# A change to a kernel

A Trainium2 kernel in raw Bass. Each change is traced through the code before it is run; then its result is given, and at the end why.

## The inputs

From the reference program:

~~~python
kernel_name = 'mk_decoder_preln_d2_seqx_r4_66f58d'
~~~

The reference program's inputs, by name, type and shape:

~~~text
x: float32 [8, 512, 256]
ctx_1024: float32 [8, 512, 256]
mask_BxS2_bf1: bool [8, 512]
L0_attn_q_w: float32 [256, 256]
L0_attn_q_b: float32 [256]
L0_attn_k_w: float32 [256, 256]
L0_attn_k_b: float32 [256]
L0_attn_v_w: float32 [256, 256]
L0_attn_v_b: float32 [256]
L0_attn_pk_w: float32 [256, 256]
L0_attn_pk_b: float32 [256]
L0_attn_pv_w: float32 [256, 256]
L0_attn_pv_b: float32 [256]
L0_xattn_W_q: float32 [256, 256]
L0_xattn_W_kv: float32 [256, 512]
L0_xattn_W_c: float32 [256, 256]
L0_ffn_w_gate: float32 [1024, 256]
L0_ffn_w_up: float32 [1024, 256]
L0_ffn_w_down: float32 [256, 1024]
L1_attn_W_qkv: float32 [256, 3072]
L1_attn_W_out: float32 [1024, 256]
L1_xattn_Wq: float32 [256, 256]
L1_xattn_bq: float32 [256]
L1_xattn_Wk: float32 [256, 256]
L1_xattn_bk: float32 [256]
L1_xattn_Wv: float32 [256, 256]
L1_xattn_bv: float32 [256]
L1_xattn_Wo: float32 [256, 256]
L1_xattn_bo: float32 [256]
L1_ffn_router_W: float32 [256, 8]
L1_ffn_router_b: float32 [8]
L1_ffn_W1: float32 [8, 256, 1024]
L1_ffn_b1: float32 [8, 1024]
L1_ffn_W2: float32 [8, 1024, 256]
L1_ffn_b2: float32 [8, 256]
~~~

## The kernel

This version passes the check below. Parts that the changes do not touch are left out, as marked.

~~~python
from contextlib import ExitStack
import numpy as np
import concourse.bass as bass
from concourse import mybir
F32 = mybir.dt.float32
BF16 = mybir.dt.bfloat16
F32R = mybir.dt.float32r
I32 = mybir.dt.int32
U32 = mybir.dt.uint32
U8 = mybir.dt.uint8
ALU = mybir.AluOpType
ACT = mybir.ActivationFunctionType
AX = mybir.AxisListType
P = 128
B, T, C = 8, 512, 256
NT = T // P
KC = C // P
NX = B * NT
H = 16
EPS = 1e-5
MASKED = -1e9
NEG = -1e30
class Loop:
    def __init__(self, sem, per, before=0):
        self.sem, self.per, self.before = sem, per, before
    def credit(self, eng):
        if self.before:
            eng.wait_ge(self.sem, self.before)
        if self.per > self.before:
            eng.sem_inc(self.sem, self.per - self.before)
    def wait(self, eng, it, k):
        if it is not None:
            assert self.per + k > 0
            eng.wait_ge(self.sem, it * self.per + (self.per + k))
        elif k > 0:
            eng.wait_ge(self.sem, k)
class Space:
    def __init__(self, nc, ctx, name):
        self.nc, self.ctx, self.name, self.sems = nc, ctx, name, []
    def sb(self, name, shape, dt=F32):
        return self.ctx.enter_context(self.nc.sbuf_tensor(f"{self.name}_{name}", shape, dt))
    def ps(self, name, shape, dt=F32):
        return self.ctx.enter_context(self.nc.psum_tensor(f"{self.name}_{name}", shape, dt))
    def sem(self, name):
        self.sems.append(self.ctx.enter_context(self.nc.semaphore(f"{self.name}_{name}")))
        return self.sems[-1]
    def clear(self):
        with self.nc.Block() as block:
            @block.sync
# ... lines 50 to 94 stand in the diff
    PER_G = UNITS // GROUPS
    LEAD = 13
    QROWS, MROWS = 3 * D + 1, 3 * D + 3
    NQK = 4
    QK_ORDER = (1, 0, 3, 2)
    SLOTS, BANKS, PTS = 3, 2, 10
    ident = consts["ident"]
    scale = float(D) ** -0.5
# ... lines 103 to 158 left out
        return sorted((st for st in at if st[0] in kinds), key=when)
# ... lines 160 to 175 left out
    bank, emptied, holder, open_value = {}, {}, [None] * BANKS, None
    used, turn_of = [-1] * BANKS, 0
    for n, st in enumerate(pe_steps):
        if st[0] in ("max", "exact"):
# ... lines 180 to 187 left out
    slot, reused, seen = {}, {}, []
    for st in pe_steps:
        if st[0] in ("max", "exact"):
# ... lines 191 to 212 left out
    for st in pe_steps:
# ... lines 214 to 219 left out
    with ExitStack() as ctx:
        s = Space(nc, ctx, name)
        h_tok = x_mem[:, 0:NT, :]
        hT, cT = s.sb("hT", [P, KC, T]), s.sb("cT", [P, 2, KC, T])
# ... lines 224 to 226 left out
        parts = s.sb("parts", [P, NQK, 2, T], F32R)
        qs, ks = s.sb("qs", [P, PAIRS, T], F32R), s.sb("ks", [P, PAIRS, T], F32R)
        ones = s.sb("ones", [2, T], F32R)
        nmax = s.sb("nmax", [P, 2, 4, 2 * NT])
# ... lines 231 to 235 left out
        stats, mv, rstd, half, eps = s.sb("stats", [P, NT, 6]), s.sb("mv", [P, NT, 2]), s.sb("rstd", [P, NT]), s.sb("half", [P, NT]), s.sb("eps", [P, NT])
        minus, shift = s.sb("minus", [P, NT]), s.sb("shift", [P, NT])
# ... lines 238 to 240 left out
        W = s.ps("W", [P, BANKS, 512])
        s_load, s_set, s_pad, s_qmask, s_init = s.sem("load"), s.sem("set"), s.sem("pad"), s.sem("qmask"), s.sem("init")
# ... lines 243 to 246 left out
        s_full, s_act, s_dve = s.sem("full"), s.sem("by_act"), s.sem("by_dve")
        s_guarded, s_maxed, s_scored, s_exped, s_valued = (s.sem(n) for n in ("guarded", "maxed", "scored", "exped", "valued"))
        s_stat, s_root, s_htok, s_high, s_mhi, s_inv = (s.sem(n) for n in ("stat", "root", "htok", "high", "mhi", "inv"))
# ... lines 250 to 266 left out
        def stack_dmas(eng, g, which, r, parts_of, sem):
            qk = g // 2 * 2 + which
            stack = (qs, ks)[which]
            pair = slice(2 * g, 2 * g + 2)
# ... lines 271 to 644 left out
            def _(pe):
                pe_program(pe)
            @block.scalar
            def _(act):
                act_program(act)
            @block.vector
            def _(dve):
                dve_program(dve)
            @block.gpsimd
            def _(pool):
                pool_program(pool)
            @block.sync
            def _(sp):
                sp_program(sp)
        s.clear()
def window_attention(nc, name, x_mem, consts, wq_d, wk_d, wv_d, wo_d, ctx_d, rope, bias_d):
    D, R, PAIRS, GROUPS = 16, 2, H // 2, H // 4
# ... lines 662 to 666 left out
    NQK = 4
    QK_ORDER = (1, 0, 3, 2)
    SLOTS, BANKS, PTS = 2, 4, 8
    ident, ident_bf = consts["ident"], consts["ident_bf"]
    scale = float(D) ** -0.5
# ... lines 672 to 733 left out
        return sorted((st for st in at if st[0] in kinds), key=when)
# ... lines 735 to 751 left out
    bank, emptied, holder, open_value = {}, {}, [None] * BANKS, None
    used, turn_of = [-1] * BANKS, 0
    for n, st in enumerate(pe_steps):
        if st[0] in COVERS + ("max", "exact"):
# ... lines 756 to 763 left out
    slot, reused, seen = {}, {}, []
    for st in pe_steps:
        if st[0] in COVERS:
# ... lines 767 to 789 left out
    for st in pe_steps:
# ... lines 791 to 799 left out
        h_tok = x_mem[:, 0:NT, :]
        hT, cT = s.sb("hT", [P, KC, T]), s.sb("cT", [P, 2, KC, T])
# ... lines 802 to 804 left out
        parts = s.sb("parts", [P, NQK, 2, T], F32R)
        qs, ks = s.sb("qs", [P, PAIRS, T], F32R), s.sb("ks", [P, PAIRS, T], F32R)
        ones = s.sb("ones", [2, T], F32R)
        nmax = s.sb("nmax", [P, 2, 4, 2 * NT])
# ... lines 809 to 813 left out
        stats, mv, rstd, half, eps = s.sb("stats", [P, NT, 6]), s.sb("mv", [P, NT, 2]), s.sb("rstd", [P, NT]), s.sb("half", [P, NT]), s.sb("eps", [P, NT])
        minus, shift = s.sb("minus", [P, NT]), s.sb("shift", [P, NT])
        bqk, bqs = s.sb("bqk", [P, 3 * KC]), s.sb("bqs", [P, KC])
        bvs, bo = s.sb("bvs", [P, KC, P]), s.sb("bo", [P, C])
        band = s.sb("band", [P, 2, 4, 2 * P], BF16)
        band32 = PT[:, 0:2, :, :].rearrange("p h r (i c) -> p h (r i) c", i=2)
        S = s.ps("S", [P, SLOTS, R, 512])
        W = s.ps("W", [P, BANKS, 512])
        s_load, s_set, s_pad, s_ones, s_init = s.sem("load"), s.sem("set"), s.sem("pad"), s.sem("ones"), s.sem("init")
# ... lines 823 to 827 left out
        s_full, s_act, s_dve = s.sem("full"), s.sem("by_act"), s.sem("by_dve")
        s_guarded, s_maxed, s_scored, s_exped, s_valued = (s.sem(n) for n in ("guarded", "maxed", "scored", "exped", "valued"))
        s_stat, s_root, s_htok, s_high, s_mhi, s_inv = (s.sem(n) for n in ("stat", "root", "htok", "high", "mhi", "inv"))
# ... lines 831 to 1258 left out
            def _(pe):
                pe_program(pe)
            @block.scalar
            def _(act):
                act_program(act)
            @block.vector
            def _(dve):
                dve_program(dve)
            @block.gpsimd
            def _(pool):
                pool_program(pool)
            @block.sync
            def _(sp):
                sp_program(sp)
        s.clear()
def self_attention(nc, x_mem, consts, wq_d, wk_d, wv_d, wo_d):
    D = 64
# ... lines 1276 to 1278 left out
    ident = consts["ident"]
    scale = float(D) ** -0.5
    def plan(which):
        steps = []
# ... lines 1283 to 1322 left out
    def drained_by(kind):
        return "act" if kind in ("v", "mt") else "dve"
# ... lines 1325 to 1328 left out
    for kind in ("exact", "max", "av", "sum"):
        counted[kind] = lambda k, kind=kind: k == kind
    class Pass:
        def __init__(self, which, prev=None):
# ... lines 1333 to 1342 left out
    first, last = Pass("first", whole), Pass("last", whole)
    BANKS = 3
    with ExitStack() as ctx:
        s = Space(nc, ctx, "self1")
        h_tok = x_mem[:, 0:NT, :]
# ... lines 1348 to 1352 left out
        nmax = s.sb("nmax", [P, NT, P])
# ... lines 1354 to 1360 left out
        stats, mv, rstd, half, eps = s.sb("stats", [P, NT, 6]), s.sb("mv", [P, NT, 2]), s.sb("rstd", [P, NT]), s.sb("half", [P, NT]), s.sb("eps", [P, NT])
        minus, shift = s.sb("minus", [P, NT]), s.sb("shift", [P, NT])
# ... lines 1363 to 1365 left out
        W = s.ps("W", [P, BANKS, 512])
        s_load, s_set, s_cast, s_low = s.sem("load"), s.sem("set"), s.sem("cast"), s.sem("low")
# ... lines 1368 to 1371 left out
        ring_full = loop("ring_full", "ring")
        drained = {"act": loop("drained_act", "act"), "dve": loop("drained_dve", "dve")}
        split = loop("split", "split")
        scored, exped = loop("scored", "exact"), loop("exped", "exact")
# ... lines 1376 to 1379 left out
        normed, s_stat, rooted = Loop(s.sem("normed"), NT, NT), Loop(s.sem("stat"), 2 * NT, 2 * NT), Loop(s.sem("rooted"), 4, 4)
# ... lines 1381 to 1385 left out
            def _(sp):
                for t, d, sem in zip(raw, (wq_d, wk_d, wv_d), s_weight):
                    sp.dma_start(t, d.rearrange("(k p) n -> p k n", p=P)).then_inc(sem, 16)
                sp.dma_start(wo[:, :, :], wo_d.rearrange("(k p) n -> p k n", p=P)).then_inc(s_load, 16)
            @block.vector
            def _(dve):
                dve.memset(half[:, :], -0.5).then_inc(s_set, 1)
                dve.memset(eps[:, :], EPS).then_inc(s_set, 1)
                dve.memset(minus[:, :], -1.0).then_inc(s_set, 1)
                dve.memset(ones[:, :], 1.0).then_inc(s_set, 1)
                dve.memset(ones_r[:, :].bitcast(F32), 1.0).then_inc(s_set, 1)
                dve.memset(nmax[:, :, :], 0.0).then_inc(s_set, 1)
# ... lines 1398 to 1506 left out
        def scalar_steps(act, b, order):
            for st in order.steps:
# ... lines 1509 to 1516 left out
                if kind == "htok":
# ... lines 1518 to 1522 left out
                    for i in range(NT):
                        act.activation(h_tok[:, i, :], next_x(b, i), ACT.Identity, bias=shift[:, i:i + 1],
                                       scale=rstd[:, i:i + 1]).then_inc(normed.sem, 1)
# ... lines 1526 to 1545 left out
        def vector_steps(dve, b, order):
            n_max = 0
            done = drained["dve"].sem
            for st in order.steps:
# ... lines 1550 to 1584 left out
                elif kind == "out":
                    ring_full.wait(dve, b, order.nth["ring"][st])
                    xt = x_mem[:, bass.ds(b * NT + (NT + n), 1), :].rearrange("p a c -> p (a c)")
                    dve.tensor_tensor(xt, bank_of(order, st)[:, 0:C], xt, ALU.add).then_inc(done, 1)
        def gpsimd_steps(pool, b, order):
            for kind, n, rel in order.steps:
                if kind == "stat":
# ... lines 1592 to 1598 left out
                    pool.tensor_tensor(shift[:, :], shift[:, :], minus[:, :], ALU.mult).then_inc(rooted.sem, 1)
# ... lines 1600 to 1607 left out
        with nc.Block() as block:
            @block.tensor
            def _(pe):
                tensor_steps(pe, None, first)
                for counter in (ring_full, scored, guarded, valued):
                    counter.credit(pe)
                with pe.Fori(0, B - 1) as b:
                    tensor_steps(pe, b, whole)
                tensor_steps(pe, B - 1, last)
            @block.scalar
            def _(act):
                scalar_steps(act, None, first)
                for counter in (drained["act"], split, exped, lifted, normed):
                    counter.credit(act)
                with act.Fori(0, B - 1) as b:
                    scalar_steps(act, b, whole)
                scalar_steps(act, B - 1, last)
            @block.vector
            def _(dve):
                vector_steps(dve, None, first)
                for counter in (drained["dve"], s_stat, maxed, scaled):
                    counter.credit(dve)
                with dve.Fori(0, B - 1) as b:
                    vector_steps(dve, b, whole)
                vector_steps(dve, B - 1, last)
            @block.gpsimd
            def _(pool):
                gpsimd_steps(pool, None, first)
                for counter in (rooted, added):
                    counter.credit(pool)
                with pool.Fori(0, B - 1) as b:
                    gpsimd_steps(pool, b, whole)
# ... lines 1640 to 1663 stand in the diff
            last = max(m for m in range(len(self.before.steps)) if m % self.banks == n)
            self.before.wait_drained(pe, it, self.before.steps[last], -1)
        return self.bank(st)
    def wait_full(self, eng, it, st, iterations=0):
        self.full.wait(eng, it, self.place[st] + 1 + iterations * self.full.per)
    def wait_drained(self, eng, it, st, iterations=0):
        d = self.drained[self.engine(st)]
        d.wait(eng, it, self.nth[st] + iterations * d.per)
LOOKBACK, TOPK, PHRASE = 64, 16, 32
BAND = LOOKBACK + P
GONE = -3e38
def band_attention(nc, x_mem, consts, a):
    ident = consts["ident"]
    scale = float(C) ** -0.5
    def attending(h):
        two = (2 * h, 2 * h + 1)
# ... lines 1680 to 1706 stand in the diff
        pair, epair, nmax = s.sb("pair", [P, NT, 2]), s.sb("epair", [P, NT, 2]), s.sb("nmax", [P, NT])
        E = s.sb("E", [P, NT, BAND])
        Wt = s.sb("Wt", [P, NT, 2 * P])
        WT = s.sb("WT", [P, 2, 2 * P])
        sumb, total, rinv, wphr = s.sb("sumb", [P, NT]), s.sb("total", [P, NT]), s.sb("rinv", [P, NT]), s.sb("wphr", [P, NT])
        stats, mv, rstd = s.sb("stats", [P, NT, 6]), s.sb("mv", [P, NT, 2]), s.sb("rstd", [P, NT])
        half, eps = s.sb("half", [P, NT]), s.sb("eps", [P, NT])
# ... lines 1714 to 1755 stand in the diff
                    if n == 0:
                        ring.wait_drained(pe, b, ("norm", KC - 1), -1)
                    dst = ring.free_bank(pe, b, (kind, n))
                    for c in range(KC):
                        m = pe.matmul(dst, w3[:, c, n * P:(n + 1) * P], hT[:, c, :], start=(c == 0), stop=(c == KC - 1))
                    m.then_inc(ring.full.sem, 1)
                elif kind == "v":
# ... lines 1763 to 1765 left out
                    m.then_inc(ring.full.sem, 1)
                elif kind == "score":
                    if n == 0:
                        ring.wait_drained(pe, b, proj[-1])
                    ready.wait(pe, b, n + 1 - NT)
# ... lines 1771 to 1773 left out
                    m.then_inc(scored.sem, 1)
                elif kind == "norm":
                    dst = ring.free_bank(pe, b, (kind, n))
                    normed.wait(pe, b, NT)
                    for i in range(NT):
                        m = pe.transpose(dst[:, i * P:(i + 1) * P], h_tok[:, i, n * P:(n + 1) * P], ident)
                    m.then_inc(ring.full.sem, 1)
                elif kind == "flip":
                    dst = ring.free_bank(pe, b, (kind, n))
                    weighted.wait(pe, b, n + 1)
                    for k in range(0 if n else 1, 2):
                        m = pe.transpose(dst[:, k * P:(k + 1) * P], Wt[:, n, k * P:(k + 1) * P], ident)
                    m.then_inc(ring.full.sem, 1)
# ... lines 1787 to 1792 stand in the diff
                                  start=(k == first), stop=(k == 1))
                    for k in range(first, 2):
                        m = pe.matmul(dst[:, C:2 * C], phraseT[:, k, :], vv[:, n - 1 + k, C:2 * C],
                                      start=(k == first), stop=(k == 1))
                    m.then_inc(ring.full.sem, 1)
        def scalar_steps(act, b, order, ring):
            for st in order:
                kind, n = st
                if kind == "exp":
                    ready.wait(act, b, n + 1 - NT)
                    act.activation(E[:, n, :], Sm[:, n, :], ACT.Exp, bias=nmax[:, n:n + 1]).then_inc(exped.sem, 1)
                    act.activation(epair[:, n, :], pair[:, n, :], ACT.Exp, bias=nmax[:, n:n + 1]).then_inc(exped.sem, 1)
# ... lines 1805 to 1807 left out
                src, done = ring.bank(st), ring.drained["act"].sem
                if kind == "proj":
                    which, c = n // KC, n % KC
                    if which == 0:
                        act.activation(qT[:, c, :], src, ACT.Identity, bias=b3s[:, c:c + 1], scale=scale).then_inc(done, 1)
                    else:
                        act.activation(kk[:, c, which - 1, LOOKBACK:], src, ACT.Identity, bias=b3[:, n:n + 1]).then_inc(done, 1)
# ... lines 1815 to 1822 stand in the diff
                n_done[0] += 1
                ins.then_inc(stepped.sem, 1)
            def stepped_through(before_search=False):
# ... lines 1826 to 1833 stand in the diff
                    step(dve.tensor_tensor(Sm[:, i, :], S[:, i, 0:BAND], bias[:, 0 if i == 0 else 1, :], ALU.add))
                    for t, at in enumerate((shift, phrase)):
                        step(dve.tensor_tensor_reduce(junk[:, 2 * (i % 2) + t, :], S[:, i, t * BAND:(t + 1) * BAND], at[:, :], 1.0, 0.0,
                                                      ALU.mult, ALU.add, pair[:, i, t:t + 1]))
                stepped_through(True)
# ... lines 1839 to 1846 left out
                dve.sem_inc(ready.sem, len(two))
# ... lines 1848 to 1853 left out
            def weigh(two):
# ... lines 1855 to 1859 left out
                for i in two:
                    dve.scalar_tensor_tensor(out=Wt[:, i, P - LOOKBACK:], in0=shift[:, :], scalar=epair[:, i, 0:1], in1=E[:, i, :],
                                             op0=ALU.mult, op1=ALU.add).then_inc(weighted.sem, 1)
# ... lines 1863 to 1867 left out
                if two[0] == 0:
                    step(dve.tensor_scalar(rinv[:, 0:1], rinv[:, 0:1], after_first[:, :], None, ALU.mult))
                    stepped_through()
                for i in two:
                    step(dve.tensor_scalar(wphr[:, i:i + 1], epair[:, i, 1:2], rinv[:, i:i + 1], None, ALU.mult))
                stepped_through()
# ... lines 1874 to 1881 stand in the diff
                        dve.bn_aggr(mv[:, i, :], stats[:, i, :]).then_inc(s_stat.sem, 1)
                elif kind == "htok":
# ... lines 1884 to 1890 stand in the diff
                elif kind == "weigh":
                    weigh((2 * n, 2 * n + 1))
# ... lines 1893 to 1942 stand in the diff
FC = INNER // P
def ternary_ffn(nc, x_mem, consts, a):
    ident_bf = consts["ident_bf"]
    HALVES = 2
    order = []
# ... lines 1948 to 1954 left out
    ending = [("raise", NT - 1), ("turn_p", NT - 2), ("quant", NT - 1), ("down", NT - 2), ("turn_p", NT - 1), ("down", NT - 1)]
    ring_steps = [st for st in order if st[0] in ("turn_x", "turn_p", "down")]
    def drained_by(kind, n):
        return "dve" if kind == "down" else "act"
    with ExitStack() as ctx:
# ... lines 1960 to 1965 left out
        h_tok = s.sb("h_tok", [P, NT, C])
# ... lines 1967 to 1975 left out
        stats, mv, rstd = s.sb("stats", [P, NT, 6]), s.sb("mv", [P, NT, 2]), s.sb("rstd", [P, NT])
        half, eps = s.sb("half", [P, NT]), s.sb("eps", [P, NT])
        GU = s.ps("GU", [P, 2, 2, 512])
        W = s.ps("W", [P, 4, 512])
        s_load, s_set, s_fence = s.sem("load"), s.sem("set"), s.sem("fence")
        s_sum, s_tot, s_q = s.sem("sum"), s.sem("tot"), s.sem("q")
        ring = Ring(s, W, 4, ring_steps, drained_by)
# ... lines 1983 to 1989 left out
        s_stat = Loop(s.sem("stat"), 2 * NT)
        rooted = Loop(s.sem("rooted"), 2)
        stepped = Loop(s.sem("stepped"), 5 * NT + 5)
# ... lines 1993 to 2018 left out
        s_first, s_p1, s_p2, s_p3 = s.sem("first"), s.sem("first_root"), s.sem("first_q"), s.sem("first_turned")
        with nc.Block() as block:
            @block.sync
            def _(sp):
                for n in names:
                    k = KC if n != "down" else FC
                    sp.dma_start(w[n][:, :].rearrange("p (k n) -> p k n", k=k),
                                 a[f"L0_ffn_w_{n}T"].rearrange("(k p) n -> p k n", p=P)).then_inc(s_load, 16)
# ... lines 2027 to 2065 left out
            def _(pool):
                pool.wait_ge(s_set, 2)
                pool.wait_ge(s_first, 2 * NT)
                pool.tensor_tensor(rstd[:, :], mv[:, :, 1], eps[:, :], ALU.add).then_inc(s_p1, 1)
                pool.wait_ge(s_p1, 1)
                pool.tensor_tensor(rstd[:, :], rstd[:, :], half[:, :], ALU.pow).then_inc(s_p1, 1)
            @block.tensor
            def _(pe):
                pe.wait_ge(s_p2, 1)
                turn_x(pe, s_p3)
                pe.wait_ge(s_set, 4)
                pe.wait_ge(s_sum, 3)
                pe.matmul(W[:, 0, 0:3], ones[:, :], part[:, :], start=True, stop=True).then_inc(s_tot, 1)
            @block.scalar
            def _(act):
                act.wait_ge(s_p3, 1)
                act.copy(hqT[:, :, :].rearrange("p c t -> p (c t)"), W[:, ring.place[("turn_x", 0)] % 4, :].bitcast(BF16)).then_inc(s_p3, 1)
# ... lines 2083 to 2142 left out
            def next_tile(i):
                return x_mem[:, bass.ds(b * NT + (2 * NT + i), 1), :].rearrange("p a c -> p (a c)")
# ... lines 2145 to 2191 left out
            def _(pe):
                for sem in (ring.full, gated):
                    sem.credit(pe)
                with pe.Fori(0, B) as b:
                    tensor_steps(pe, b, order)
                tensor_steps(pe, B, ending)
            @block.scalar
            def _(act):
                for sem in (ring.drained["act"], silued, raised):
                    sem.credit(act)
                with act.Fori(0, B) as b:
                    scalar_steps(act, b, order)
                scalar_steps(act, B, ending)
            @block.vector
            def _(dve):
                for sem in (ring.drained["dve"], multiplied, scaled, quantised, x_quantised, s_stat, stepped, refreshed):
                    sem.credit(dve)
                with dve.Fori(0, B) as b:
                    vector_steps(dve, b, order)
                vector_steps(dve, B, ending)
            @block.gpsimd
            def _(pool):
                rooted.credit(pool)
                with pool.Fori(0, B) as b:
                    s_stat.wait(pool, b, 2 * NT)
                    pool.tensor_tensor(rstd[:, :], mv[:, :, 1], eps[:, :], ALU.add).then_inc(rooted.sem, 1)
                    rooted.wait(pool, b, 1)
                    pool.tensor_tensor(rstd[:, :], rstd[:, :], half[:, :], ALU.pow).then_inc(rooted.sem, 1)
# ... lines 2220 to 2237 left out
def route(nc, x_all, consts, a, sorted_rows, W2, b1T, b2B, owner, s_w, s_bias):
    ident = consts["ident"]
    E = EXPERTS
# ... lines 2241 to 2246 left out
        hT = s.sb("hT", [P, 2, C])
# ... lines 2248 to 2253 left out
        cnt, tiles, start, end = s.sb("cnt", [P, E]), s.sb("tiles", [P, E]), s.sb("start", [P, 2, E]), s.sb("end", [P, E])
        over, own = s.sb("over", [P, SLOTS + AHEAD, E]), s.sb("own", [P, SLOTS + AHEAD])
        stats = consts["spare"][:, 3 * NX * E:3 * NX * E + NX * 6].rearrange("p (t s) -> p t s", s=6)
        mv, rstd = s.sb("mv", [P, NX, 2]), s.sb("rstd", [P, NX])
        half = s.sb("half", [P, NX])
        tr = s.ps("tr", [P, 2, 512])
# ... lines 2260 to 2262 left out
        s_load, s_set, s_stat, s_mv, s_root, s_h = (s.sem(n) for n in ("load", "set", "stat", "mv", "root", "h"))
        s_tr, s_hT, s_lg, s_lgd = (s.sem(n) for n in ("tr", "hT", "lg", "lgd"))
# ... lines 2265 to 2409 left out
def experts(nc, s, consts, a, sorted_rows, out, W2, b1T, b2B, owner, s_w, s_bias):
    DEEP = 3
    assert SLOTS % DEEP == 0 and AHEAD >= 2
    ident = consts["ident"]
# ... lines 2414 to 2422 left out
    s_turned, s_moved, s_first, s_act, s_dve, s_second, s_y = (s.sem(n) for n in ("turned", "moved", "first", "by_act", "by_dve", "second", "y"))
# ... lines 2424 to 2450 left out
        def _(sp):
            for n in range(DEEP):
                sp.dma_start(xs[:, n, :], tiles[n, :, 0:C]).then_inc(s_loaded[n], 16)
                load_w1(sp, n, expert_of(sp, n))
            for n in range(DEEP):
                sp.dma_start(rest[:, n, :], tiles[n, :, C:ROW]).then_inc(s_rest[n], 16)
        @block.tensor
        def _(pe):
            pe.wait_ge(s_loaded[0], 16)
            turn(pe, 0)
            pe.wait_ge(s_moved, 1)
            pe.wait_ge(s_w1[0], 16)
            first_product(pe, 0)
            pe.wait_ge(s_loaded[1], 16)
            turn(pe, 1)
# ... lines 2466 to 2476 left out
        def _(dve):
            e = expert_of(dve, 0)
            dve.wait_ge(s_bias, 32)
            dve.wait_ge(s_first, 1)
            relu_by_dve(dve, 0, e)
            dve.sem_inc(s_y, 1)
        @block.gpsimd
        def _(pool):
            pool.sem_inc(s_freed, DEEP)
    with nc.Block() as block:
# ... lines 2487 to 2504 left out
        def _(act):
            with act.Fori(0, SLOTS // DEEP) as t:
                for j in range(DEEP):
                    e_next = expert_of(act, t * DEEP + (j + 1))
                    act.wait_ge(s_first, t * DEEP + (j + 2))
                    relu_by_act(act, j + 1, e_next)
                    act.wait_ge(s_turned, t * DEEP + (j + 3))
                    copy_x(act)
# ... lines 2513 to 2527 left out
        def _(pool):
            for n in range(SLOTS):
                pool.wait_ge(s_y, n + 2)
                pool.indirect_dma_start(out=out, out_offset=bass.IndirectOffsetOnAxis(ap=rest[:, n % DEEP, TOKEN - C:TOKEN - C + 1].bitcast(I32), axis=0),
                                        in_=y[:, n % DEEP, :], in_offset=None, bounds_check=B * T - 1, oob_is_err=False).then_inc(s_stored, 16)
                pool.wait_ge(s_stored, 16 * (n + 1))
                pool.sem_inc(s_freed, 1)
# ... lines 2535 to 2551 left out
def build(nc, a, outs, phases=("band", "cross0", "ffn", "self", "cross1", "moe")):
    with ExitStack() as ctx:
        s = Space(nc, ctx, "all")
        x_mem = s.sb("x", [P, NT + NX + NT, C])
        x_all = x_mem[:, NT:, :]
        ident, ident_bf = s.sb("ident", [P, P]), s.sb("ident_bf", [P, P], BF16)
        s_x, s_c, s_id = s.sem("x"), s.sem("c"), s.sem("ident")
        consts = {"ident": ident[:, :], "ident_bf": ident_bf[:, :], "window_band": a["window_band"], "lows_d": a["lows"],
                  "x_loaded": s_x, "spare": x_mem[:, 0:NT, :].rearrange("p n c -> p (n c)")}
        with nc.Block() as block:
# ... lines 2562 to 2573 stand in the diff
                dve.memset(x_mem[:, NT + NX:, :], 0.0).then_inc(s_c, 1)
                dve.wait_ge(s_id, 16)
                dve.tensor_copy(ident_bf[:, :], ident[:, :]).then_inc(s_c, 1)
                dve.wait_ge(s_c, 3)
        if "band" in phases:
            band_attention(nc, x_mem, consts, a)
# ... lines 2580 to 2588 left out
                             a["ctx_T"], (a["cos1"], a["sin1"], a["turn1"]),
                             (a["L1_xattn_bqkv"], a["L1_xattn_bo"]))
        if "moe" in phases:
            mixture(nc, x_all, consts, a, outs)
        else:
            with nc.Block() as block:
# ... lines 2595 to 2601 stand in the diff
    d = np.arange(P) % 32 // 2
    w = f(1.0) / f(10000.0) ** (np.arange(1, D + 1, 2, dtype=f) / f(D))
    ang = np.arange(1, T + 1, dtype=f)[None, :] * w[(d // 2)][:, None]
    sign0 = np.where(d % 2 == 0, -1.0, 1.0)[:, None]
    cos0, sin0 = np.cos(ang).astype(f), (np.sin(ang) * sign0).astype(f)
    turn0 = np.zeros((P, P), f)
    turn0[np.arange(P) ^ 2, np.arange(P)] = 1
    half = D // 2
# ... lines 2610 to 2617 left out
def spread_order():
    D = C // H
# ... lines 2620 to 2649 left out
    c["slot_no"] = np.broadcast_to(np.arange(SLOTS + AHEAD, dtype=f), (P, SLOTS + AHEAD)).copy()
    return c
def laid_out(inputs):
    a = {k: np.asarray(v) for k, v in inputs.items()}
    m = shape_constants()
# ... lines 2655 to 2663 stand in the diff
    for n in ("gate", "up", "down"):
        m[f"L0_ffn_w_{n}T"] = a[f"L0_ffn_w_{n}"].T
    qkv = a["L1_attn_W_qkv"].reshape(C, -1, 3)
    for n, name in enumerate("qkv"):
        m[f"L1_attn_W_{name}"] = qkv[:, :, n]
    m["L1_attn_W_out"] = a["L1_attn_W_out"]
    for n in "qkvo":
        order = spread if n in "qk" else slice(None)
# ... lines 2672 to 2678 left out
def program(nc, arrays, phases=None):
# ... lines 2680 to 2690 left out
~~~

## The check

Each version is built for the chip and then run in the instruction-level simulator with its race detector on. The run must end, and the outputs must be finite and agree with the reference within bounds. A version can fail by a data race, a semaphore race, a deadlock, NaN or inf, wrong values, a read of memory that it has not written, or a refusal by the build. The simulator fills memory that was never written with NaN and refuses most reads of bytes that still belong to an earlier tile.

## Change 1, to the kernel above

~~~diff
--- before.py
+++ after.py
@@ -50,45 +50,6 @@
             def _(sp):
                 for sem in self.sems:
                     sp.sem_clear(sem)
-def first_norm(nc, name, x_all, ident, h_tok, hT, tr):
-    with ExitStack() as ctx:
-        s = Space(nc, ctx, name + "_first")
-        stats, mv, rstd = s.sb("stats", [P, NT, 6]), s.sb("mv", [P, NT, 2]), s.sb("rstd", [P, NT])
-        half = s.sb("half", [P, NT])
-        s_stats, s_mv, s_pool, s_h, s_tr, s_ev = (s.sem(n) for n in ("stats", "mv", "pool", "h", "tr", "ev"))
-        with nc.Block() as block:
-            @block.vector
-            def _(dve):
-                for i in range(NT):
-                    dve.bn_stats(stats[:, i, :], x_all[:, i, :]).then_inc(s_stats, 1)
-                dve.wait_ge(s_stats, NT)
-                for i in range(NT):
-                    dve.bn_aggr(mv[:, i, :], stats[:, i, :]).then_inc(s_mv, 1)
-                dve.wait_ge(s_tr, 2)
-                dve.tensor_copy(hT[:, 1, :], tr[:, 1, :]).then_inc(s_ev, 1)
-            @block.gpsimd
-            def _(pool):
-                pool.memset(half[:, :], -0.5).then_inc(s_pool, 1)
-                pool.wait_ge(s_mv, NT)
-                pool.tensor_scalar(rstd[:, :], mv[:, :, 1], EPS, None, ALU.add).then_inc(s_pool, 1)
-                pool.wait_ge(s_pool, 2)
-                pool.tensor_tensor(rstd[:, :], rstd[:, :], half[:, :], ALU.pow).then_inc(s_pool, 1)
-                pool.wait_ge(s_pool, 3)
-                for i in range(NT):
-                    pool.tensor_scalar(h_tok[:, i, :], x_all[:, i, :], mv[:, i, 0:1], rstd[:, i:i + 1],
-                                       ALU.subtract, ALU.mult).then_inc(s_h, 1)
-            @block.tensor
-            def _(pe):
-                pe.wait_ge(s_h, NT)
-                for c in range(KC):
-                    for i in range(NT):
-                        t = pe.transpose(tr[:, c, i * P:(i + 1) * P], h_tok[:, i, c * P:(c + 1) * P], ident)
-                    t.then_inc(s_tr, 1)
-            @block.scalar
-            def _(act):
-                act.wait_ge(s_tr, 1)
-                act.copy(hT[:, 0, :], tr[:, 0, :]).then_inc(s_ev, 1)
-        s.clear()
 def spread_attention(nc, name, x_mem, consts, wq_d, wk_d, wv_d, wo_d, ctx_d, rope, mask_d):
     D, R, PAIRS, GROUPS = 16, 2, H // 2, H // 4
     UNITS = PAIRS * NT
@@ -1640,24 +1601,34 @@
                 gpsimd_steps(pool, B - 1, last)
         s.clear()
 class Ring:
-    def __init__(self, s, tensor, banks, steps, drained_by, before=None):
+    def __init__(self, s, tensor, banks, steps, drained_by, before=None, start=(), banks_of=None):
         self.tensor, self.banks, self.steps = tensor, banks, steps
         self.before = before or self
         self.who = [drained_by(*st) for st in steps]
         self.place = {st: n for n, st in enumerate(steps)}
+        self.banks_of = banks_of
         self.engines = sorted(set(self.who))
         self.nth, seen = {}, {e: 0 for e in self.engines}
         for st, e in zip(steps, self.who):
             seen[e] += 1
             self.nth[st] = seen[e]
-        self.full = before.full if before else Loop(s.sem("ring_full"), len(steps))
-        self.drained = before.drained if before else {e: Loop(s.sem("drained_" + e), seen[e]) for e in self.engines}
+        started = {e: sum(drained_by(*st) == e for st in start) for e in self.engines}
+        shared = before or banks_of
+        self.full = shared.full if shared else Loop(s.sem("ring_full"), len(steps), len(start))
+        self.drained = shared.drained if shared else {e: Loop(s.sem("drained_" + e), seen[e], started[e]) for e in self.engines}
     def engine(self, st):
         return self.who[self.place[st]]
+    def bank_no(self, st):
+        return (self.banks_of or self).place[st] % self.banks
     def bank(self, st):
-        return self.tensor[:, self.place[st] % self.banks, :]
+        return self.tensor[:, self.bank_no(st), :]
     def free_bank(self, pe, it, st):
         n = self.place[st]
+        if self.banks_of:
+            users = [t for t in self.steps[:n] if self.bank_no(t) == self.bank_no(st)]
+            if users:
+                self.wait_drained(pe, it, users[-1])
+            return self.bank(st)
         if n >= self.banks:
             self.wait_drained(pe, it, self.steps[n - self.banks])
         else:
@@ -1680,27 +1651,30 @@
         return ([("exp", n) for n in two] + [("weigh", h)], [("flip", n) for n in two], [("out", n) for n in two])
     (weigh0, flip0, out0), (weigh1, flip1, out1) = attending(0), attending(1)
     proj = [("proj", n) for n in range(3 * KC)]
-    order = proj[:2] + weigh0 + [("stat", 0)] + proj[2:4] + flip0 + proj[4:5] + out0 + weigh1 + [("htok", 0)]
-    order += flip1 + proj[5:] + out1 + [("score", i) for i in range(NT)]
-    order += [("v", 0), ("choose", 0)] + [("v", i) for i in range(1, NT)] + [("choose", 1)]
-    order += [("norm", c) for c in range(KC)]
-    ending = weigh0 + flip0 + out0 + weigh1 + flip1 + out1
+    scores, values = [("score", i) for i in range(NT)], [("v", i) for i in range(NT)]
+    turned = [("norm", c) for c in range(KC)]
+    order = proj[:2] + weigh0 + proj[2:4] + weigh1 + proj[4:] + [("stat", 0)] + flip0 + out0 + [("htok", 0)] + flip1 + out1
+    order += scores[:2] + [("choose", 0)] + values + turned + scores[2:] + [("choose", 1)]
+    starting = [st for st in order if st[0] in ("stat", "htok", "proj", "score", "choose", "v", "norm")]
+    ending = weigh0 + weigh1 + flip0 + out0 + flip1 + out1
     def in_ring(steps):
         return [st for st in steps if st[0] in ("proj", "flip", "out", "v", "norm")]
     def drained_by(kind, n):
-        return "act" if kind in ("proj", "flip", "norm") else "dve"
+        return "dve" if kind == "out" else "act"
     with ExitStack() as ctx:
         s = Space(nc, ctx, "band")
         w3 = s.sb("w3", [P, KC, 3 * C])
         wvv = s.sb("wvv", [P, KC, 2 * C])
         b3, b3s, bvv = s.sb("b3", [P, 3 * KC]), s.sb("b3s", [P, KC]), s.sb("bvv", [P, 2 * C])
+        table = s.sb("table", [P, 4 * BAND + 2 * P + 1])
         h_tok, hT = s.sb("h_tok", [P, NT, C]), s.sb("hT", [P, KC, T])
         qT = s.sb("qT", [P, KC, T])
         kk = s.sb("kk", [P, KC, 2, LOOKBACK + T])
         vv = s.sb("vv", [P, NT, 2 * C])
-        bias, shift, phrase = s.sb("bias", [P, 2, BAND]), s.sb("shift", [P, BAND]), s.sb("phrase", [P, BAND])
-        phraseT = s.sb("phraseT", [P, 2, P])
-        after_first = s.sb("after_first", [P, 1])
+        bias = table[:, 0:2 * BAND].rearrange("p (n k) -> p n k", n=2)
+        shift, phrase = table[:, 2 * BAND:3 * BAND], table[:, 3 * BAND:4 * BAND]
+        phraseT = table[:, 4 * BAND:4 * BAND + 2 * P].rearrange("p (n k) -> p n k", n=2)
+        after_first = table[:, 4 * BAND + 2 * P:]
         junk = s.sb("junk", [P, 4, BAND])
         Sm, taken8, taken16 = s.sb("Sm", [P, NT, BAND]), s.sb("taken8", [P, 2, BAND]), s.sb("taken16", [P, NT, BAND])
         best8, next8 = s.sb("best8", [P, NT, 8]), s.sb("next8", [P, NT, 8])
@@ -1714,42 +1688,69 @@
         S = s.ps("S", [P, NT, 512])
         W = s.ps("W", [P, 4, 512])
         s_load, s_set, s_fence, s_b3s = s.sem("load"), s.sem("set"), s.sem("fence"), s.sem("b3s")
-        ring = Ring(s, W, 4, in_ring(order), drained_by)
+        s_stat0, s_root0, s_h0, s_turn0 = (s.sem(n) for n in ("stat0", "root0", "h0", "turn0"))
+        ring = Ring(s, W, 4, in_ring(order), drained_by, start=in_ring(starting))
+        first_ring = Ring(s, W, 4, in_ring(starting), drained_by, banks_of=ring)
         last_ring = Ring(s, W, 4, in_ring(ending), drained_by, ring)
-        scored = Loop(s.sem("scored"), NT)
-        ready = Loop(s.sem("ready"), NT)
+        scored = Loop(s.sem("scored"), NT, NT)
+        ready = Loop(s.sem("ready"), NT, NT)
         exped = Loop(s.sem("exped"), 2 * NT)
         weighted = Loop(s.sem("weighted"), NT)
-        s_stat = Loop(s.sem("stat"), 2 * NT)
-        rooted, normed = Loop(s.sem("rooted"), 2), Loop(s.sem("normed"), NT)
-        stepped = Loop(s.sem("stepped"), NT * 12 + NT // 2 + 1)
-        N_LOADS = 18
+        biased = Loop(s.sem("biased"), NT, NT)
+        s_stat = Loop(s.sem("stat"), 2 * NT, 2 * NT)
+        rooted, normed = Loop(s.sem("rooted"), 2, 2), Loop(s.sem("normed"), NT, NT)
+        CHOOSE = 16
+        stepped = Loop(s.sem("stepped"), NT * 12 + NT // 2 + 1, 2 * CHOOSE)
+        s_x = [s.sem(f"x_rest{n}") for n in range(2)]
+        N_LOADS = 5
         with nc.Block() as block:
             @block.sync
             def _(sp):
-                loads = [(w3[:, :, n * C:(n + 1) * C], a[f"L0_attn_{w}_wT"].rearrange("(k p) n -> p k n", p=P))
-                         for n, w in enumerate(("q", "k", "pk"))]
-                loads += [(wvv[:, :, n * C:(n + 1) * C], a[f"L0_attn_{w}_wT"].rearrange("(k p) n -> p k n", p=P))
-                          for n, w in enumerate(("v", "pv"))]
-                loads += [(b3[:, n * KC + c:n * KC + c + 1], a[f"L0_attn_{w}_b"][c * P:(c + 1) * P].unsqueeze(1))
-                          for n, w in enumerate(("q", "k", "pk")) for c in range(KC)]
-                loads += [(bvv[:, n * C:(n + 1) * C], a[f"L0_attn_{w}_b"].unsqueeze(0).partition_broadcast(P))
-                          for n, w in enumerate(("v", "pv"))]
-                loads += [(bias[:, :, :], a["band_bias"]), (shift[:, :], a["band_shift"]), (phrase[:, :], a["phrase"]),
-                          (phraseT[:, :, :], a["phrase_T"]), (after_first[:, :], a["after_first"])]
-                assert len(loads) == N_LOADS, len(loads)
-                for dst, src in loads:
+                for dst, src in ((w3[:, :, :], a["L0_attn_w3"].rearrange("(k p) n -> p k n", p=P)), (b3[:, :], a["L0_attn_b3"]),
+                                 (table[:, :], a["band_table"]), (wvv[:, :, :], a["L0_attn_wvv"].rearrange("(k p) n -> p k n", p=P)),
+                                 (bvv[:, :], a["L0_attn_bvv"].unsqueeze(0).partition_broadcast(P))):
                     sp.dma_start(dst, src).then_inc(s_load, 16)
+                for n in range(1, B):
+                    sp.dma_start(x_mem[:, NT + n * NT:NT + (n + 1) * NT, :],
+                                 a["x"][n * T:(n + 1) * T, :].rearrange("(n p) c -> p n c", p=P)).then_inc(s_x[n > 1], 16)
             @block.vector
             def _(dve):
-                dve.memset(half[:, :], -0.5).then_inc(s_set, 1)
-                dve.memset(eps[:, :], EPS).then_inc(s_set, 1)
+                dve.wait_ge(consts["x_loaded"], 16)
+                for i in range(NT):
+                    dve.bn_stats(stats[:, i, :], x_mem[:, NT + i, :]).then_inc(s_stat0, 1)
+                dve.wait_ge(s_stat0, NT)
+                for i in range(NT):
+                    dve.bn_aggr(mv[:, i, :], stats[:, i, :]).then_inc(s_stat0, 1)
                 dve.memset(kk[:, :, :, 0:LOOKBACK], 0.0).then_inc(s_set, 1)
                 dve.memset(Wt[:, :, 0:P - LOOKBACK], 0.0).then_inc(s_set, 1)
-                for t in (Sm, taken16, pair, vv):
-                    dve.memset(t[:, :, :], 0.0).then_inc(s_set, 1)
-                dve.memset(nmax[:, :], 0.0).then_inc(s_set, 1)
-        first_norm(nc, "band", x_mem[:, NT:, :], ident, h_tok, hT, W)
+                dve.wait_ge(s_root0, 4)
+                for i in range(NT):
+                    dve.tensor_scalar(h_tok[:, i, :], x_mem[:, NT + i, :], mv[:, i, 0:1], rstd[:, i:i + 1],
+                                      ALU.subtract, ALU.mult).then_inc(s_h0, 1)
+                dve.wait_ge(s_turn0, 2)
+                dve.tensor_copy(hT[:, 1, :], W[:, 1, :]).then_inc(s_set, 1)
+            @block.gpsimd
+            def _(pool):
+                pool.memset(half[:, :], -0.5).then_inc(s_root0, 1)
+                pool.memset(eps[:, :], EPS).then_inc(s_root0, 1)
+                pool.wait_ge(s_root0, 2)
+                pool.wait_ge(s_stat0, 2 * NT)
+                pool.tensor_tensor(rstd[:, :], mv[:, :, 1], eps[:, :], ALU.add).then_inc(s_root0, 1)
+                pool.wait_ge(s_root0, 3)
+                pool.tensor_tensor(rstd[:, :], rstd[:, :], half[:, :], ALU.pow).then_inc(s_root0, 1)
+            @block.tensor
+            def _(pe):
+                pe.wait_ge(s_h0, NT)
+                for c in range(KC):
+                    for i in range(NT):
+                        m = pe.transpose(W[:, c, i * P:(i + 1) * P], h_tok[:, i, c * P:(c + 1) * P], ident)
+                    m.then_inc(s_turn0, 1)
+            @block.scalar
+            def _(act):
+                act.wait_ge(s_turn0, 1)
+                act.copy(hT[:, 0, :], W[:, 0, :]).then_inc(s_b3s, 1)
+                act.wait_ge(s_load, 16 * N_LOADS)
+                act.activation(b3s[:, :], b3[:, 0:KC], ACT.Identity, scale=scale).then_inc(s_b3s, 1)
         def tensor_steps(pe, b, order, ring):
             for kind, n in order:
                 if kind == "proj":
@@ -1787,6 +1788,7 @@
                 elif kind == "out":
                     dst = ring.free_bank(pe, b, (kind, n))
                     ring.wait_drained(pe, b, ("flip", n))
+                    biased.wait(pe, b, n + 1 - NT)
                     first = 0 if n else 1
                     for k in range(first, 2):
                         pe.matmul(dst[:, 0:C], WT[:, n % 2, k * P:(k + 1) * P], vv[:, n - 1 + k, 0:C],
@@ -1815,8 +1817,14 @@
                 elif kind == "flip":
                     first = 0 if n else P
                     act.copy(WT[:, n % 2, first:], src[:, first:2 * P]).then_inc(done, 1)
+                elif kind == "v":
+                    act.copy(vv[:, n, :], src).then_inc(done, 1)
                 elif kind == "norm":
                     act.copy(hT[:, n, :], src).then_inc(done, 1)
+        def tile_of(b, n, ahead):
+            if b is None:
+                return x_mem[:, (1 + ahead) * NT + n, :]
+            return x_mem[:, bass.ds(b * NT + ((2 + ahead) * NT + n), 1), :].rearrange("p a c -> p (a c)")
         def vector_steps(dve, b, order, ring):
             n_done = [0]
             def step(ins):
@@ -1826,8 +1834,6 @@
                 stepped.wait(dve, b, n_done[0])
                 if before_search:
                     dve.sem_inc(s_fence, 1)
-            def next_tile(i):
-                return x_mem[:, bass.ds(b * NT + (2 * NT + i), 1), :].rearrange("p a c -> p (a c)")
             def choose(two):
                 for i in two:
                     scored.wait(dve, b, i + 1)
@@ -1874,8 +1880,9 @@
             for st in order:
                 kind, n = st
                 if kind == "stat":
+                    normed.wait(dve, b, 0)
                     for i in range(NT):
-                        dve.bn_stats(stats[:, i, :], next_tile(i)).then_inc(s_stat.sem, 1)
+                        dve.bn_stats(stats[:, i, :], tile_of(b, i, 1)).then_inc(s_stat.sem, 1)
                     s_stat.wait(dve, b, NT)
                     dve.sem_inc(s_fence, 1)
                     for i in range(NT):
@@ -1884,7 +1891,7 @@
                     rooted.wait(dve, b, 2)
                     ring.wait_full(dve, b, ("norm", KC - 1), -1)
                     for i in range(NT):
-                        dve.tensor_scalar(h_tok[:, i, :], next_tile(i), mv[:, i, 0:1], rstd[:, i:i + 1],
+                        dve.tensor_scalar(h_tok[:, i, :], tile_of(b, i, 1), mv[:, i, 0:1], rstd[:, i:i + 1],
                                           ALU.subtract, ALU.mult).then_inc(normed.sem, 1)
                 elif kind == "choose":
                     choose((2 * n, 2 * n + 1))
@@ -1893,50 +1900,59 @@
                 elif kind == "out":
                     ring.wait_full(dve, b, st)
                     src, done = ring.bank(st), ring.drained["dve"].sem
-                    xt = x_mem[:, bass.ds(b * NT + n, 1), :].rearrange("p a c -> p (a c)")
+                    xt = tile_of(b, n, -1)
                     step(dve.scalar_tensor_tensor(out=xt, in0=src[:, 0:C], scalar=rinv[:, n:n + 1], in1=xt, op0=ALU.mult, op1=ALU.add))
                     stepped_through()
                     dve.scalar_tensor_tensor(out=xt, in0=src[:, C:2 * C], scalar=wphr[:, n:n + 1], in1=xt, op0=ALU.mult, op1=ALU.add).then_inc(done, 1)
+            assert order is ending or n_done[0] == (2 * CHOOSE if order is starting else stepped.per), n_done
+        def gpsimd_steps(pool, b, order, ring):
+            for kind, n in order:
+                if kind == "stat":
+                    s_stat.wait(pool, b, 2 * NT)
+                    normed.wait(pool, b, 0)
+                    pool.tensor_tensor(rstd[:, :], mv[:, :, 1], eps[:, :], ALU.add).then_inc(rooted.sem, 1)
+                    rooted.wait(pool, b, 1)
+                    pool.tensor_tensor(rstd[:, :], rstd[:, :], half[:, :], ALU.pow).then_inc(rooted.sem, 1)
                 elif kind == "v":
-                    ring.wait_full(dve, b, st)
-                    dve.tensor_tensor(vv[:, n, :], ring.bank(st), bvv[:, :], ALU.add).then_inc(ring.drained["dve"].sem, 1)
-            assert order is ending or n_done[0] == stepped.per, n_done
+                    ring.wait_drained(pool, b, (kind, n))
+                    pool.tensor_tensor(vv[:, n, :], vv[:, n, :], bvv[:, :], ALU.add).then_inc(biased.sem, 1)
         with nc.Block() as block:
             @block.tensor
             def _(pe):
+                pe.wait_ge(s_load, 16 * N_LOADS)
+                tensor_steps(pe, None, starting, first_ring)
                 for sem in (ring.full, scored):
                     sem.credit(pe)
-                pe.wait_ge(s_load, 16 * N_LOADS)
-                with pe.Fori(0, B) as b:
+                with pe.Fori(0, B - 1) as b:
                     tensor_steps(pe, b, order, ring)
-                tensor_steps(pe, B, ending, last_ring)
+                tensor_steps(pe, B - 1, ending, last_ring)
             @block.scalar
             def _(act):
+                act.wait_ge(s_b3s, 2)
+                scalar_steps(act, None, starting, first_ring)
                 for sem in (ring.drained["act"], exped):
                     sem.credit(act)
-                act.wait_ge(s_load, 16 * N_LOADS)
-                act.activation(b3s[:, :], b3[:, 0:KC], ACT.Identity, scale=scale).then_inc(s_b3s, 1)
-                act.wait_ge(s_b3s, 1)
-                with act.Fori(0, B) as b:
+                with act.Fori(0, B - 1) as b:
                     scalar_steps(act, b, order, ring)
-                scalar_steps(act, B, ending, last_ring)
+                scalar_steps(act, B - 1, ending, last_ring)
             @block.vector
             def _(dve):
+                dve.wait_ge(s_load, 16 * N_LOADS)
+                dve.wait_ge(s_x[0], 16)
+                vector_steps(dve, None, starting, first_ring)
                 for sem in (ring.drained["dve"], ready, weighted, s_stat, normed, stepped):
                     sem.credit(dve)
-                dve.wait_ge(s_load, 16 * N_LOADS)
-                dve.wait_ge(consts["x_loaded"], 32)
-                with dve.Fori(0, B) as b:
+                dve.wait_ge(s_x[1], 16 * (B - 2))
+                with dve.Fori(0, B - 1) as b:
                     vector_steps(dve, b, order, ring)
-                vector_steps(dve, B, ending, last_ring)
+                vector_steps(dve, B - 1, ending, last_ring)
             @block.gpsimd
             def _(pool):
-                rooted.credit(pool)
-                with pool.Fori(0, B) as b:
-                    s_stat.wait(pool, b, 2 * NT)
-                    pool.tensor_tensor(rstd[:, :], mv[:, :, 1], eps[:, :], ALU.add).then_inc(rooted.sem, 1)
-                    rooted.wait(pool, b, 1)
-                    pool.tensor_tensor(rstd[:, :], rstd[:, :], half[:, :], ALU.pow).then_inc(rooted.sem, 1)
+                gpsimd_steps(pool, None, starting, first_ring)
+                for sem in (rooted, biased):
+                    sem.credit(pool)
+                with pool.Fori(0, B - 1) as b:
+                    gpsimd_steps(pool, b, order, ring)
         s.clear()
 ROUND = 1.5 * 2.0 ** 23
 INNER = 1024
@@ -2562,12 +2578,11 @@
             @block.sync
             def _(sp):
                 sp.dma_start(ident[:, :], a["ident"]).then_inc(s_id, 16)
-                for n, (first, end) in enumerate(((0, NT), (NT, NX))):
-                    sp.dma_start(x_all[:, first:end, :], a["x"][first * P:end * P, :].rearrange("(n p) c -> p n c", p=P)).then_inc(s_x, 16)
-                    if n == 0:
-                        sp.wait_ge(s_x, 16)
+                for n in range(1 if "band" in phases else B):
+                    sp.dma_start(x_all[:, n * NT:(n + 1) * NT, :],
+                                 a["x"][n * T:(n + 1) * T, :].rearrange("(n p) c -> p n c", p=P)).then_inc(s_x, 16)
                 if "band" not in phases:
-                    sp.wait_ge(s_x, 32)
+                    sp.wait_ge(s_x, 16 * B)
             @block.vector
             def _(dve):
                 dve.memset(x_mem[:, 0:NT, :], 0.0).then_inc(s_c, 1)
@@ -2595,7 +2610,7 @@
                 @block.sync
                 def _(sp):
                     sp.dma_start(outs.rearrange("(n p) c -> p n c", p=P), x_all[:, 0:NX, :]).then_inc(s_x, 16)
-                    sp.wait_ge(s_x, 48)
+                    sp.wait_ge(s_x, 16 * ((1 if "band" in phases else B) + 1))
 def rotation_tables():
     D = C // H
     f = np.float32
@@ -2655,9 +2670,12 @@
     m["x"] = a["x"].reshape(B * T, C)
     m["ctx_T"] = a["ctx_1024"].transpose(0, 2, 1)
     m["mask"] = a["mask_BxS2_bf1"].view(np.uint8)
-    for n in ("q", "k", "v", "pk", "pv"):
-        m[f"L0_attn_{n}_wT"] = a[f"L0_attn_{n}_w"].T
-        m[f"L0_attn_{n}_b"] = a[f"L0_attn_{n}_b"]
+    m["L0_attn_w3"] = np.concatenate([a[f"L0_attn_{n}_w"].T for n in ("q", "k", "pk")], 1)
+    m["L0_attn_wvv"] = np.concatenate([a[f"L0_attn_{n}_w"].T for n in ("v", "pv")], 1)
+    m["L0_attn_b3"] = np.concatenate([a[f"L0_attn_{n}_b"].reshape(KC, P) for n in ("q", "k", "pk")]).T
+    m["L0_attn_bvv"] = np.concatenate([a[f"L0_attn_{n}_b"] for n in ("v", "pv")])
+    parts = [m.pop(n).reshape(P, -1) for n in ("band_bias", "band_shift", "phrase", "phrase_T", "after_first")]
+    m["band_table"] = np.concatenate(parts, 1)
     spread = spread_order()
     m["L0_xattn_W_q"], m["L0_xattn_W_c"] = a["L0_xattn_W_q"][:, spread], a["L0_xattn_W_c"]
     m["L0_xattn_W_k"], m["L0_xattn_W_v"] = a["L0_xattn_W_kv"][:, :C][:, spread], a["L0_xattn_W_kv"][:, C:]
~~~

### Trace

1. The diff, in order.
- `first_norm` is deleted, with its stats, `half` and six semaphores.
- `Ring` gains `start` and `banks_of`, affecting `full`, `drained`, `bank_no` and `free_bank`.
- `order`, `starting` and `ending` are rebuilt, and `drained_by` sends only "out" to DVE.
- `table` replaces five constant tensors. `Loop` objects get `before` values, `biased` and `s_x` are new, and loads go from 18 to 5.
- The first block computes tile 0's norm. The memsets of `Sm`, `taken16`, `pair`, `vv` and `nmax` are gone.
- PE "out" waits on `biased`, ACT copies `vv`, and `tile_of` replaces `next_tile`.
- The main block runs `starting`, B-1 loop trips, then `ending`. The x DMAs move, and `laid_out` concatenates the weights.

2. Ring places in `order`: proj0-5 are 0-5, flip0,1 are 6,7, out0,1 are 8,9, flip2,3 are 10,11, out2,3 are 12,13, v0-3 are 14-17, norm0,1 are 18,19. That is 20 steps, a multiple of 4, so `n - banks` stays consistent over trips. ACT drains 6+4+4+2 = 16 a trip and DVE drains 4. `starting` has 12 ring steps, all drained by ACT.

3. Do the credits line up? `full` is `Loop(20, before 12)`: PE waits for 12 and adds 8, giving 20. `drained["act"]` waits for 12 and adds 4, giving 16. `drained["dve"]` adds 4. In trip 0, proj0 waits for norm1 at iteration -1: 0+16+16-16 = 16, reached only after the credit, hence after all 12 starting drains. Trip 3 waits for 64. The ending, with b=7, waits for v2 of trip 6 as 7*16+13 = 125, and the total by then is 128. Its first "flip" drain is 129. The counts agree.

4. Can a starting wait be met by the credit instead of its own step? ACT's `full` waits are at most 12, and PE credits only after `full` is 12. PE's starting waits on `drained` are at most 8 and pool's at most 10, and ACT credits only after 12. The `Loop.credit` line `eng.wait_ge(self.sem, self.before)` closes this.

5. Starting banks come from `ring.place`: proj 0,1,2,3,0,1; v0-3 are 2,3,0,1; norm0,1 are 2,3. `free_bank` picks the last earlier user: proj4 waits proj0, v0 waits proj2, v1 proj3, v2 proj4, v3 proj5, norm0 v0, norm1 v1. Bank 0 and bank 1 were read in the first block by ACT and DVE. Are those reads over? The removed code had `hT[:, 1, :]` written by DVE with `s_ev` that nobody waited on before the next block's projections, so the passing version needs the block end to join engines. That join also covers the `kk` and `Wt` memsets and `hT[:, 1, :]`.

6. First block: does each read follow its write? DVE waits `x_loaded` 16, the single DMA of tile 0. `s_stat0` reaches 4, then 8. Pool waits `s_root0` 2 after its two memsets, adds (3), waits 3, then pow (4), which honours the Trainium skill's GPSIMD warning that consecutive Pool instructions are no barrier. DVE waits 4 before `h_tok`, PE waits `s_h0` 4, ACT reads bank 0 after `s_turn0` 1 while PE writes bank 1, and DVE reads bank 1 after 2. Different banks may be accessed together, as the skill's PSUM page states. `s_b3s` counts to 2 and ACT waits for 2.

7. Loads: five DMAs on `s_load`, full total 80 waited for, so no partial count is trusted. ACT waits for it in the first block. Does pool read `bvv` unguarded? Its add waits for ACT's drain of v, and ACT passed the 80 wait before that. Covered.

8. x tiles: tile 1 is on `s_x[0]`, waited at 16. Tiles 2-7 are six DMAs on `s_x[1]`, waited at 16*6 = 96. `tile_of(None, i, 1)` is index 8+i, tile 1. In trip b it is 4b+12+i, tile b+2; trip 6 gives 36-39, inside 40, the zeroed pad. "out" uses 4b+4+n, tile b; the ending reaches 32-35, tile 7. The final store waits 32 on `s_x`, which gets 16+16.

9. Were the removed memsets needed? Before, trip 0 consumed zeros. Now `starting` runs choose0 and choose1 and v0-3 on tile 0, so `Sm`, `pair`, `nmax` and `vv` get real contents before exp and out. Exp waits `ready` 4b+n+1, and all four are raised in `starting`. flip0 and out0 use only k=1, whose bytes are written. The remaining lines of choose are left out; the printed ones write `Sm` and `pair` before search.

10. `vv` has three accessors. ACT copies v_n after `full`; pool waits `wait_drained(pool, b, (kind, n))` and adds in place; PE out n waits `biased` at 4b+n+1, covering `vv[n-1]` and `vv[n]`. ACT's next overwrite follows `full` of a v that PE issues after out3, which itself waited for 4b+4. The Trainium skill says matmuls complete in program order, so that overwrite follows the reads. At the ending, waits are 29-32 and the total is 4+28 = 32.

11. Does splitting the scores expose `qT`, `kk` or `S`? score2,3 now follow norm on PE, but read `qT` and `kk`, not `hT`. ACT next writes those after `full` of the following trip's proj, later in PE order. Score n waits `ready` 4b+n+1 before rewriting bank n of S. choose0 reads banks 0,1 while PE writes 2,3. S takes 4 banks and W takes 4, all 8.

12. Deadlock in a loop trip. DVE: weigh0, weigh1, stat, out0,1, htok, out2,3, choose0, choose1. v2 waits out2's drain and v3 out3's, both before choose. norm waits htok, which waits pool's `rooted` and last trip's norm `full`. choose1 waits score2,3, which wait norm. out0 waits last trip's `biased`. Pool does stat before v. No edge returns. In `starting`, stat and htok need only tile 1 and pool, so norm is reached.

13. Is `rstd` or `stats` overwritten too early? Both stat branches wait `normed` at 4b+4, that is, the prior htok done. In `starting`, k=0 gives no wait, and the block join covers it. WT: flip2 follows out0 on PE, so ACT's rewrite of `WT[:, 0]` follows its read. `rinv` and `wphr` use per-tile columns in the printed lines.

14. Step count: `CHOOSE` 16 per half is asserted. With 12 per tile and 3 extra, choose 8, out 1, wphr 1 leaves 2 per tile for weigh, plus 2 reciprocals and `after_first`: 51, consistent. Some of those lines are left out.

15. Operands: `table` has 768+256+1 = 1025 columns, and the concatenation gives 384+192+192+256+1. `b3` is (6,P) transposed, column n*KC+c. `w3` and `wvv` column order matches the slices. All operands start at partition 0, and pool touches only SBUF.

16. The ACT filter before `src, done = ...` is left out. If it names kinds, v would be skipped; nothing printed shows that. Other callers of `first_norm` are likewise unseen.

17. No fault was found. The riskiest new access is PE's read of `vv` after an ACT copy and a pool add, closed by `biased.wait(pe, b, n + 1 - NT)`; the bank map in `starting` is closed by the `banks_of` branch. Forecast: the version passes, with the residual risk in the unseen lines.

Verdict before the run: it passes the check (chance of passing: 86 in 100).

### Result

The version passed the check. It also gave the right result on a Trainium2 chip.

## Why change 1 passed

A near version failed with a semaphore race:

~~~text
SemaphoreRace: SP (I-82) increments semaphore 100:all_x from 16 to 32 and is not ordered after DVE (I-92)'s wait for it >= 16, which can be met by SP (I-53) (incremented it to 16) and also by this update: on hardware the wait may pass after either.
~~~

From that version to this one (the hunks that bear on the fault; 4 others are left out):

~~~diff
--- before.py
+++ after.py
@@ -1702,5 +1702,5 @@
         CHOOSE = 16
         stepped = Loop(s.sem("stepped"), NT * 12 + NT // 2 + 1, 2 * CHOOSE)
-        s_x = consts["x_loaded"]
+        s_x = [s.sem(f"x_rest{n}") for n in range(2)]
         N_LOADS = 5
         with nc.Block() as block:
@@ -1713,8 +1713,8 @@
                 for n in range(1, B):
                     sp.dma_start(x_mem[:, NT + n * NT:NT + (n + 1) * NT, :],
-                                 a["x"][n * T:(n + 1) * T, :].rearrange("(n p) c -> p n c", p=P)).then_inc(s_x, 16)
+                                 a["x"][n * T:(n + 1) * T, :].rearrange("(n p) c -> p n c", p=P)).then_inc(s_x[n > 1], 16)
             @block.vector
             def _(dve):
-                dve.wait_ge(s_x, 16)
+                dve.wait_ge(consts["x_loaded"], 16)
                 for i in range(NT):
                     dve.bn_stats(stats[:, i, :], x_mem[:, NT + i, :]).then_inc(s_stat0, 1)
@@ -1938,9 +1939,9 @@
             def _(dve):
                 dve.wait_ge(s_load, 16 * N_LOADS)
-                dve.wait_ge(s_x, 32)
+                dve.wait_ge(s_x[0], 16)
                 vector_steps(dve, None, starting, first_ring)
-                for sem in (ring.drained["dve"], ready, weighted, s_stat, stepped):
+                for sem in (ring.drained["dve"], ready, weighted, s_stat, normed, stepped):
                     sem.credit(dve)
-                dve.wait_ge(s_x, 16 * B)
+                dve.wait_ge(s_x[1], 16 * (B - 2))
                 with dve.Fori(0, B - 1) as b:
                     vector_steps(dve, b, order, ring)
@@ -2610,5 +2611,5 @@
                 def _(sp):
                     sp.dma_start(outs.rearrange("(n p) c -> p n c", p=P), x_all[:, 0:NX, :]).then_inc(s_x, 16)
-                    sp.wait_ge(s_x, 16 * B + 16)
+                    sp.wait_ge(s_x, 16 * ((1 if "band" in phases else B) + 1))
 def rotation_tables():
     D = C // H
~~~

The easiest place to break was the arrival of x. Tile 0 is loaded in `build` on `consts["x_loaded"]`, and tiles 1 to 7 are loaded by `band_attention` while DVE already works on tile 0.

The line that keeps this right is `s_x = [s.sem(f"x_rest{n}") for n in range(2)]`, used as `.then_inc(s_x[n > 1], 16)`. At DVE's waits each count can then have one meaning: `x_loaded` at 16 is tile 0, `s_x[0]` at 16 is tile 1, and `s_x[1]` at 16*6 = 96 is all of tiles 2 to 7.

The near version had `s_x = consts["x_loaded"]`, so SP's new loads raised the semaphore on which DVE ran `dve.wait_ge(s_x, 16)`. The message names that: SP (I-82) takes `all_x` from 16 to 32, unordered after DVE (I-92)'s wait for 16, which SP (I-53) was meant to meet. Its `dve.wait_ge(s_x, 32)` likely had the same fault; the message does not name it.

The rule comes from the message. The Trainium skill's DMA page gives the chip's reason: two DMAs in flight on one semaphore can fill each other's count. The near version's effect on a chip was not run.

The trace in hindsight. The forecast was right. Step 8, with step 6's "the single DMA of tile 0", decided it: tile 1 alone on `s_x[0]`, six DMAs on `s_x[1]` waited for at their full 96. It checked the totals without stating why tile 1 needs its own semaphore, and step 17 ranked `vv` as riskier.

Recounted: 16 ACT drains a trip, 125 against 128 in the ending, `biased` 29 to 32, index 36 to 39 of 40, 1025 columns, 51 steps.

Steps 5 and 13 rested on an inferred join at block end, step 14 on unseen lines of choose and weigh, step 16 on an unseen ACT filter. The pass settles these for the simulator, and the correct result was also obtained on the chip.

To carry over. When one load is split into several DMAs that arrive while earlier data is in use, check for each wait that every later DMA that raises the same semaphore is ordered after the wait or after the increments that the wait counts; if not, use a separate semaphore, or wait only for the full total.
